# A change to a kernel

A Trainium2 kernel in Tile for eight cores. Each change is traced through the code before it is run; then its result is given, and at the end why.

## The inputs

From the reference program:

~~~python
kernel_name = 'mk_seq_preln_d1_jaxref_r4_77cb8c'
_drawn_inputs = setup_float32
def setup_float32(seed: int=0):
    np.random.seed(seed)
    _w = jnp.asarray
    def _L0_attn_setup():
        import jax, jax.numpy as jnp
        import numpy as np
        BLOCK = 64
        EPS = 1e-06
        def _silu(x):
            return x * jax.nn.sigmoid(x)
        key = jax.random.key(0)
        k1, k2, k3, k4 = jax.random.split(key, 4)
        embed_dim, hidden_dim = (512, 512)
        b, n, h = (2, 1024, 16)
        x = jax.random.normal(k1, (b, n, embed_dim), dtype=jnp.float32)
        slope_rate = jax.random.uniform(k2, (h, 1, 1), dtype=jnp.float32, minval=0.01, maxval=1.0)
        W_qkvu = jax.random.normal(k3, (4 * hidden_dim, embed_dim), dtype=jnp.float32) / np.sqrt(embed_dim)
        W_out = jax.random.normal(k4, (embed_dim, hidden_dim), dtype=jnp.float32) / np.sqrt(hidden_dim)
        return {'x': x, 'slope_rate': slope_rate, 'W_qkvu': W_qkvu, 'W_out': W_out}
    _L0_attn_in = _L0_attn_setup()
    def _L0_ffn_setup():
        import jax, jax.numpy as jnp
        import numpy as np
        HIDDEN = 512
        INTER = 1408
        B, S = (2, 512)
        def _ternary(key, shape):
            return jax.random.randint(key, shape, -1, 2).astype(jnp.float32)
        key = jax.random.key(0)
        ks = jax.random.split(key, 7)
        x = jax.random.normal(ks[0], (B, S, HIDDEN), dtype=jnp.float32)
        gate_w = _ternary(ks[1], (INTER, HIDDEN))
        up_w = _ternary(ks[2], (INTER, HIDDEN))
        down_w = _ternary(ks[3], (HIDDEN, INTER))
        gate_s = jax.random.uniform(ks[4], (INTER,), minval=0.01, maxval=0.1, dtype=jnp.float32)
        up_s = jax.random.uniform(ks[5], (INTER,), minval=0.01, maxval=0.1, dtype=jnp.float32)
        down_s = jax.random.uniform(ks[6], (HIDDEN,), minval=0.01, maxval=0.1, dtype=jnp.float32)
        return {'x': x, 'gate_w': gate_w, 'up_w': up_w, 'down_w': down_w, 'gate_s': gate_s, 'up_s': up_s, 'down_s': down_s}
    _L0_ffn_in = _L0_ffn_setup()
    _d = {'L0_attn_x': _L0_attn_in['x'], 'L0_attn_slope_rate': _L0_attn_in['slope_rate'], 'L0_attn_W_qkvu': _L0_attn_in['W_qkvu'], 'L0_attn_W_out': _L0_attn_in['W_out'], 'L0_ffn_gate_w': _L0_ffn_in['gate_w'], 'L0_ffn_up_w': _L0_ffn_in['up_w'], 'L0_ffn_down_w': _L0_ffn_in['down_w'], 'L0_ffn_gate_s': _L0_ffn_in['gate_s'], 'L0_ffn_up_s': _L0_ffn_in['up_s'], 'L0_ffn_down_s': _L0_ffn_in['down_s']}
    _x0 = _d['L0_attn_x']
    _d['L0_attn_x'] = jax.random.normal(jax.random.fold_in(jax.random.key(0), 1), (4, 1024, 512), dtype=_x0.dtype)
    del _x0
    return _d
def setup_float32(seed=0):
    import zlib
    import numpy as np
    out = dict(_drawn_inputs(seed))
    spreads = {}
    factors = {}
    for name, (base, spread) in spreads.items():
        noise = np.random.default_rng([zlib.crc32(name.encode()), seed]).standard_normal(out[name].shape)
        drawn = base * np.exp(spread * noise) if base else spread * noise
        out[name] = jnp.asarray(drawn.astype(out[name].dtype))
    for name, factor in factors.items():
        out[name] = (out[name] * factor).astype(out[name].dtype)
    return out
def setup_inputs():
    return {k: jnp.asarray(v).astype(jnp.bfloat16) for k, v in setup_float32(0).items()}
~~~

## The kernel

This version passes the check below.

~~~python
from contextlib import ExitStack
from concourse import bass, mybir
from concourse.libnrt import PhysicalAddress, logical_to_physical_core_id
from concourse.replica_groups import get_dma_mask_from_physical
BF = mybir.dt.bfloat16
F32 = mybir.dt.float32
ALU = mybir.AluOpType
ACT = mybir.ActivationFunctionType
POOL = mybir.EngineType.Pool
SP = mybir.EngineType.SP
ALL8 = ("core_a", "core_b", "hbm")
ARMS = 256
ENGINES = {mybir.EngineType.PE, mybir.EngineType.Activation, mybir.EngineType.DVE, POOL, SP}
def input_shard_spec():
    return {
        "L0_attn_x": (("core_a", "core_b"), "hbm", None),
        "L0_attn_W_out": (ALL8, None),
        "L0_ffn_gate_w": (None, ("core_b", "hbm")),
        "L0_ffn_up_w": (None, ("core_b", "hbm")),
        "L0_ffn_down_w": (ALL8, None),
        "L0_ffn_down_s": (ALL8,),
    }
def peer_of(arm, rank):
    logical = arm.logical - arm.logical % 8 + rank
    phys = logical_to_physical_core_id(logical, arm.node_id_4)
    return PhysicalAddress.from_phys(phys, arm.node_id_4)
def kernel(tc, ins, outs):
    nc = tc.nc
    out = outs[0]
    x_in = ins["L0_attn_x"]
    slope = ins["L0_attn_slope_rate"]
    wqkvu = ins["L0_attn_W_qkvu"]
    wout = ins["L0_attn_W_out"]
    gw, uw, dw = ins["L0_ffn_gate_w"], ins["L0_ffn_up_w"], ins["L0_ffn_down_w"]
    gs, us, ds_ = ins["L0_ffn_gate_s"], ins["L0_ffn_up_s"], ins["L0_ffn_down_s"]
    with ExitStack() as es:
        cp = es.enter_context(tc.sbuf_pool(name="const", bufs=1))
        wp = es.enter_context(tc.sbuf_pool(name="work", bufs=4))
        pool = es.enter_context(tc.psum_pool(name="ps", bufs=1))
        pp, sp, st = [0, 1, 2], [3, 4, 5, 6], [7]
        def ct(shape, dt, name, tag=None):
            return cp.tile(shape, dt, name=name, tag=tag or name)
        def ps(dt=F32, ring=pp):
            b = ring.pop(0)
            ring.append(b)
            return pool.tile([128, 512 if dt == F32 else 1024], dt, name="ps", tag=f"b{b}")
        ev1 = ct([128, 8, 768], BF, "ev1")
        ev2 = ct([128, 8, 1664], BF, "ev2")
        ev3 = ct([128, 8, 704], BF, "ev3")
        mine1 = ct([128, 768], BF, "mine1")
        mine2 = ct([128, 1664], BF, "mine2")
        mine3 = ct([128, 704], BF, "mine3")
        sin = ct([128, 128], BF, "sin")
        pieces = [(0, 0, 512), (1, 0, 512), (2, 0, 512), (3, 0, 256), (3, 256, 256)]
        gath = [ct([128, 8, n], BF, f"gath{i}") for i, (_, _, n) in enumerate(pieces)]
        nc.gpsimd.memset(sin[:], 0.0)
        cc = es.enter_context(
            tc.collective(
                replica_groups=[list(range(8))],
                shared_outs=[ev1[:], ev2[:], ev3[:], sin[:]] + [g[:] for g in gath],
                sems=5 + len(pieces),
            )
        )
        s_w1, s_w2, s_w3, s_st, s_l2, *s_g = cc.sems
        es.enter_context(tc.manual_schedule(engines=ENGINES))
        groups = "R p f -> S p R f"
        wz = ct([128, 512], BF, "wz")
        nc.vector.memset(wz[:], 0.0)
        pw = ps(ring=st)
        def warm_pe(n):
            for _ in range(n):
                nc.tensor.matmul(pw[:], lhsT=wz[:, 0:128], rhs=wz[:], start=True, stop=True)
        warm_pe(9)
        nhalf = ct([128, 1], F32, "nhalf")
        nc.vector.memset(nhalf[:], -0.5)
        ones = ct([128, 1], BF, "ones")
        nc.vector.memset(ones[:], 1.0)
        warm = ct([128, 1], F32, "warm")
        nc.scalar.activation(warm[:], nhalf[:], ACT.Exp)
        xs = ct([128, 4, 512], BF, "xs")
        xv = x_in[0].rearrange("(t p) f -> p t f", p=128)
        wk_n = ct([128, 4, 512], BF, "wk_n")
        wq_n = ct([128, 512], BF, "wq_n")
        kview = wqkvu[512:1024, :].rearrange("(m p) f -> p m f", p=128)
        slb = ct([128, 16], BF, "slb")
        fd = ct([16, 256], BF, "fd")
        mask = ct([128, 16, 128], BF, "mask")
        dtab = ct([128, 4, 130], BF, "dtab")
        vu = ct([128, 512], BF, "vu")
        wqs = ct([64, 512], BF, "wqs")
        nc.sync.dma_start(xs[:, 0, :], xv[:, 0, :])
        nc.sync.dma_start(
            slb[:], slope[:, :, :].rearrange("h a b -> (h a b)").partition_broadcast(128)
        )
        nc.sync.dma_start(xs[:, 1, :], xv[:, 1, :])
        nc.sync.dma_start(wk_n[:, 1:3, :], kview[:, 1:3, :])
        nc.sync.dma_start(xs[:, 2:4, :], xv[:, 2:4, :])
        for arm in tc.SwitchCoreId([SP], n=ARMS):
            r = arm.logical % 8
            nc.sync.dma_start(vu[:], wqkvu[1024 + r * 128 : 1152 + r * 128, :])
            for h in range(2):
                nc.sync.dma_start(
                    wqs[32 * h : 32 * h + 32, :],
                    wqkvu[384 * h : 384 * h + 256, :].rearrange("(g r i) f -> g r i f", g=2, r=8)[:, r, :, :])
        nc.sync.dma_start(wk_n[:, 3, :], kview[:, 3, :])
        ident = ct([128, 128], BF, "ident")
        nc.gpsimd.memset(ident[:], 0.0)
        nc.gpsimd.affine_select(
            out=ident[:], in_=ident[:], compare_op=ALU.not_equal, fill=1.0,
            base=0, pattern=[[-1, 128]], channel_multiplier=1,
        )
        dist = ct([16, 129], F32, "dist")
        nc.gpsimd.iota(dist[:], pattern=[[-1, 129]], base=128, channel_multiplier=0,
                       allow_small_or_imprecise_dtypes=True)
        nc.gpsimd.memset(fd[:, 129:256], 0.0)
        nslh = ct([16, 1], F32, "nslh")
        slsq = ct([16, 16], F32, "slsq")
        nc.vector.scalar_tensor_tensor(slsq[:], slb[0:16, :], -1.0, ident[0:16, 0:16],
                                       ALU.mult, ALU.mult, accum_out=nslh[:])
        nc.scalar.activation(fd[:, 0:129], dist[:], ACT.Exp, scale=nslh[:])
        fdd = tc.dram_tile([16, 256], BF, name="fdd")
        nc.sync.dma_start(fdd[:], fd[:])
        nc.sync.dma_start(wq_n[:], wqkvu[256:384, :])
        gu_n = ct([128, 11, 128], BF, "gu_n")
        wo_n = ct([64, 512], BF, "wo_n")
        nc.sync.dma_start(wo_n[:], wout[:, :])
        dw_n = ct([64, 1408], BF, "dw_n")
        gus = ct([22, 128], BF, "gus")
        dsc = ct([64, 1], BF, "dsc")
        def load_mask(g0, g1):
            src = fdd[:]
            nc.sync.dma_start(
                mask[:, 4 * g0 : 4 * g1, :],
                bass.AP(src.tensor, src.offset + 4 * g0 * 256 + 1,
                        [[1, 128], [256, 4 * (g1 - g0)], [1, 128]]))
        load_mask(2, 3)
        src = fdd[:]
        for j in range(4):
            nc.sync.dma_start(
                dtab[32 * j : 32 * j + 32, :, :],
                bass.AP(src.tensor, src.offset + j * 256, [[0, 32], [1024, 4], [1, 130]]))
        load_mask(1, 2)
        for arm in tc.SwitchCoreId([SP], n=ARMS):
            r = arm.logical % 8
            nc.sync.dma_start(gu_n[:], (gw if r < 4 else uw)[:, :].rearrange("(j p) f -> p j f", p=128))
        load_mask(3, 4)
        load_mask(0, 1)
        nc.sync.dma_start(dsc[:], ds_[:].unsqueeze(1))
        nc.sync.dma_start(dw_n[:], dw[:, :])
        nc.sync.dma_start(gus[0:11, :], gs[:].rearrange("(j p) -> j p", p=128))
        nc.sync.dma_start(gus[11:22, :], us[:].rearrange("(j p) -> j p", p=128))
        lamh = ct([128, 16], F32, "lamh")
        lam = ct([128, 4, 4], F32, "lam")
        base = ct([128, 16], F32, "base")
        nc.vector.memset(base[:], 0.36787944117144233)
        def chunk_decay():
            nc.gpsimd.tensor_scalar_mul(lamh[:], slb[:], 128.0)
            nc.gpsimd.tensor_tensor(lamh[:], base[:], lamh[:], ALU.pow)
            nc.gpsimd.memset(lam[:, 0, :], 1.0)
            for j in range(4):
                sl_ = slice(32 * j, 32 * j + 32)
                nc.gpsimd.tensor_copy(
                    lam[sl_, 1, :], lamh[:].rearrange("p (g j) -> p j g", j=4)[sl_, j, :])
            for c in (2, 3):
                nc.gpsimd.tensor_tensor(lam[:, c, :], lam[:, c - 1, :], lam[:, 1, :], ALU.mult)
        warm2 = ct([128, 1], F32, "warm2")
        nc.scalar.activation(warm2[:], nhalf[:], ACT.Silu)
        def evac(eng, dst, src):
            if eng == "v":
                nc.vector.tensor_copy(dst, src)
            else:
                nc.scalar.copy(dst, src)
        def transpose4(src, dst, eng, pool=None):
            p = ps(BF, pool or pp)
            for k in range(4):
                nc.tensor.transpose(
                    p[:, k * 128 : k * 128 + 128], src[:, k * 128 : k * 128 + 128], ident[:]
                )
            evac(eng, dst, p[:, 0:512].rearrange("p (k f) -> p k f", k=4))
        def ln_stats(src):
            bn = wp.tile([128, 1, 6], F32, name="bn", tag="bn")
            nc.vector.bn_stats(bn[:, 0, :], src)
            return ln_final(bn)
        def ln_final(bn):
            mv = wp.tile([128, 2], F32, name="mv", tag="mv")
            rs = wp.tile([128, 1], F32, name="rs", tag="rs")
            nc.vector.bn_aggr(mv[:], bn[:])
            nc.gpsimd.tensor_scalar_add(rs[:], mv[:, 1:2], 1e-5)
            nc.gpsimd.tensor_tensor(rs[:], rs[:], nhalf[:], ALU.pow)
            return mv, rs
        def ln_apply(src, mv, rs):
            xn = wp.tile([128, 512], BF, name="xn", tag="xn")
            nc.vector.tensor_scalar(xn[:], src, mv[:, 0:1], rs[:], ALU.subtract, ALU.mult)
            return xn
        xTh = [ct([128, 4, 256], BF, f"xT{h}") for h in range(2)]
        def xT(k, t0, t1):
            return xTh[t0 // 2][:, k, (t0 % 2) * 128 : (t0 % 2 + t1 - t0) * 128]
        def xT_dst(t):
            return xTh[t // 2][:, :, (t % 2) * 128 : (t % 2 + 1) * 128]
        wkT = ct([128, 4, 512], BF, "wkT")
        wqT = [ct([128, 4, 128], BF, f"wqT{g}") for g in range(4)]
        msl = [slice(m * 128, m * 128 + 128) for m in range(4)]
        def transk(m):
            transpose4(wk_n[:, m, :], wkT[:, :, msl[m]], "s", sp)
        s1 = [None] * 4
        s1[0] = ln_stats(xs[:, 0, :])
        s1[1] = ln_stats(xs[:, 1, :])
        xn0 = ln_apply(xs[:, 0, :], *s1[0])
        s1[2] = ln_stats(xs[:, 2, :])
        xn1 = ln_apply(xs[:, 1, :], *s1[1])
        s1[3] = ln_stats(xs[:, 3, :])
        transk(2)
        transpose4(xn0, xT_dst(0), "s")
        transk(1)
        pm = ps(BF)
        for k in range(4):
            nc.tensor.transpose(pm[:, msl[k]], vu[:, msl[k]], ident[:])
        transpose4(xn1, xT_dst(1), "v")
        xn2 = ln_apply(xs[:, 2, :], *s1[2])
        p = pm
        for k in range(4):
            nc.tensor.transpose(p[:, 512 + k * 64 : 576 + k * 64], wqs[:, msl[k]], ident[0:64, 0:64])
        nc.scalar.copy(mine1[:], p[:, 0:768])
        inc1 = cc.remote_dma_broadcast_einops(ev1[:], mine1[:], remote_sem=s_w1, repeat=groups)
        cc.wait_inc(s_w1, inc1, acquire=[ev1[:]])
        transpose4(wq_n, wqT[2][:], "s", sp)
        transk(3)
        xn3 = ln_apply(xs[:, 3, :], *s1[3])
        chunk_decay()
        kT = ct([128, 4, 512], BF, "kT")
        qT = ct([128, 4, 512], BF, "qT")
        qd = ct([128, 4, 512], BF, "qd")
        uT = [ct([128, 4, 256], BF, f"uT{h}") for h in range(2)]
        vN = ct([128, 4, 512], BF, "vN")
        kd = ct([128, 4, 512], BF, "kd")
        def wk_at(g, k):
            return wkT[:, k, msl[g]]
        def wq_at(g, k):
            return wqT[g][:, k, :]
        def gather(dst, n):
            nc.vector.tensor_copy(
                dst.rearrange("p k (r i) -> p r k i", r=8),
                ev1[:, :, 512:768].rearrange("p r (k g i) -> p r g k i", k=4, g=4)[:, :, n, :, :])
        def wq_gather(g):
            gather(wqT[g][:], {0: 0, 1: 1, 3: 2}[g])
        def proj_mm(p, w, g, t0, t1):
            for k in range(4):
                nc.tensor.matmul(p[:, t0 * 128 : t1 * 128], lhsT=w(g, k),
                                 rhs=xT(k, t0, t1), start=k == 0, stop=k == 3)
        def proj(w, dst, g):
            p = ps()
            proj_mm(p, w, g, 0, 2)
            proj_mm(p, w, g, 2, 4)
            nc.scalar.activation(dst[:, g, :], p[:], ACT.Silu)
        def qdecay(g, eng=nc.gpsimd):
            eng.tensor_tensor(
                qd[:, g, :].rearrange("p (c m) -> p c m", c=4),
                qT[:, g, :].rearrange("p (c m) -> p c m", c=4),
                dtab[:, g, 127::-1].unsqueeze(1).to_broadcast([128, 4, 128]), ALU.mult)
        gusT = ct([128, 22], F32, "gusT")
        dsf = ct([64, 1], F32, "dsf")
        dd = ct([64, 64], BF, "dd")
        def share_out():
            p = ps(ring=st)
            for k in range(4):
                nc.tensor.matmul(p[:, k * 64 : k * 64 + 64], lhsT=wo_n[:, msl[k]],
                                 rhs=ident[0:64, 0:64], start=True, stop=True)
            nc.scalar.copy(mine2[:, 1408:1664], p[:, 0:256])
        def share2():
            for j0, j1 in ((0, 6), (6, 11)):
                p = ps(BF)
                for j in range(j0, j1):
                    nc.tensor.transpose(p[:, (j - j0) * 128 : (j - j0) * 128 + 128],
                                        gu_n[:, j, :], ident[:])
                nc.scalar.copy(mine2[:, j0 * 128 : j1 * 128], p[:, 0 : (j1 - j0) * 128])
            inc2 = cc.remote_dma_broadcast_einops(ev2[:], mine2[:], remote_sem=s_w2, repeat=groups,
                                                  local_sem=s_l2)
            cc.wait_inc(s_w2, inc2, acquire=[ev2[:]])
        def ffn_scales():
            p = ps(BF)
            nc.tensor.transpose(p[:, 0:22], gus[:], ident[0:22, 0:22])
            nc.scalar.copy(gusT[:], p[:, 0:22])
        def share3():
            res = []
            for j0, j1 in ((0, 8), (8, 11)):
                p = ps()
                for j in range(j0, j1):
                    nc.tensor.matmul(p[:, (j - j0) * 64 : (j - j0) * 64 + 64],
                                     lhsT=dw_n[:, j * 128 : j * 128 + 128],
                                     rhs=dd[:], start=True, stop=True)
                res.append((p, j0, j1))
            return res
        def send3():
            inc3 = cc.remote_dma_broadcast_einops(ev3[:], mine3[:], remote_sem=s_w3, repeat=groups)
            cc.wait_inc(s_w3, inc3, acquire=[ev3[:]])
        P = [None] * 16
        def scores(g, mid=None):
            banks = [ps(ring=sp) for _ in range(4)]
            for c in range(4):
                for j in range(4):
                    sl_ = slice(32 * j, 32 * j + 32)
                    nc.tensor.matmul(banks[j][:, msl[c]], lhsT=kT[sl_, g, msl[c]],
                                     rhs=qT[sl_, g, msl[c]], start=True, stop=True)
            for j in range(4):
                pt = cp.tile([128, 4, 128], BF, name="P", tag=f"P{4 * g + j}")
                src = banks[j][:].rearrange("p (c m) -> p c m", c=4)
                if j == 3:
                    raw = wp.tile([128, 4, 128], BF, name="raw", tag="raw", bufs=4)
                    nc.scalar.copy(raw[:], src)
                    src = raw[:]
                nc.vector.tensor_tensor(
                    pt[:], src, mask[:, 4 * g + j, ::-1].unsqueeze(1).to_broadcast([128, 4, 128]),
                    ALU.mult)
                P[4 * g + j] = pt
                if mid and j == 1:
                    mid()
        def vproj(t):
            p = ps()
            for k in range(4):
                nc.tensor.matmul(p[:], lhsT=xT(k, t, t + 1), rhs=ev1[:, 0:4, msl[k]],
                                 start=k == 0, stop=k == 3)
            nc.scalar.copy(vN[:, t, :], p[:])
        kdT = ct([128, 4, 512], BF, "kdT")
        def kdecay(g):
            nc.gpsimd.tensor_tensor(
                kdT[:, g, :].rearrange("p (c m) -> p c m", c=4),
                kT[:, g, :].rearrange("p (c m) -> p c m", c=4),
                dtab[:, g, 1:129].unsqueeze(1).to_broadcast([128, 4, 128]), ALU.mult)
        def ktrans(t, ring=pp):
            p = ps(BF, ring)
            for i in range(2):
                for g in range(4):
                    nc.tensor.transpose(p[:, i * 512 + g * 128 : i * 512 + g * 128 + 128],
                                        kdT[:, g, msl[t + i]], ident[:])
            nc.scalar.copy(kd[:, t : t + 2, :], p[:].rearrange("p (t f) -> p t f", t=2))
        pk0, pq0, pk1 = ps(), ps(), ps()
        proj_mm(pk0, wk_at, 2, 0, 2)
        transpose4(xn2, xT_dst(2), "v", sp)
        proj_mm(pk1, wk_at, 1, 0, 2)
        transpose4(xn3, xT_dst(3), "v", sp)
        proj_mm(pq0, wq_at, 2, 0, 2)
        proj_mm(pk0, wk_at, 2, 2, 4)
        nc.scalar.activation(kT[:, 2, :], pk0[:], ACT.Silu)
        proj_mm(pq0, wq_at, 2, 2, 4)
        nc.scalar.activation(qT[:, 2, :], pq0[:], ACT.Silu)
        proj_mm(pk1, wk_at, 1, 2, 4)
        nc.scalar.activation(kT[:, 1, :], pk1[:], ACT.Silu)
        del pk0, pq0, pk1
        L = ct([128, 4, 128], F32, "L")
        fs = ct([128, 128], BF, "fs")
        tmp = ct([128, 128], F32, "tmp")
        def b3(a):
            return a.rearrange("p (g e) -> p g e", g=4)
        pa = None
        def states(c):
            for g in range(4):
                for j in range(4):
                    h = 4 * g + j
                    nc.tensor.matmul(
                        pa[32 * j : 32 * j + 32, c * 128 + g * 32 : c * 128 + g * 32 + 32],
                        lhsT=kd[:, c, h * 32 : h * 32 + 32], rhs=vN[:, c, h * 32 : h * 32 + 32],
                        start=True, stop=True)
        lam1 = lam[:, 1, :].unsqueeze(2).to_broadcast([128, 4, 32])
        def chain_mul(c):
            nc.vector.tensor_tensor(b3(tmp[:]), b3(L[:, c, :]), lam1, ALU.mult)
        def chain(c):
            if c == 0:
                nc.vector.tensor_copy(L[:, 1, :], pa[:, msl[0]])
            else:
                dst = L[:, c + 1, :] if c < 3 else fs[:]
                nc.vector.tensor_tensor(dst, tmp[:], pa[:, msl[c]], ALU.add)
            if c < 3:
                chain_mul(c + 1)
        def uproj(half, g):
            p = ps()
            for k in range(4):
                nc.tensor.matmul(p[:, 0:256], lhsT=ev1[:, 4 + g, msl[k]], rhs=xTh[half][:, k, :],
                                 start=k == 0, stop=k == 3)
            nc.scalar.mul(uT[half][:, g, :], p[:, 0:256], 512.0 ** 0.5)
        kdecay(2)
        kdecay(1)
        share_out()
        scores(2, lambda: wq_gather(1))
        proj(wk_at, kT, 3)
        kdecay(3)
        vproj(0)
        proj(wq_at, qT, 1)
        gather(wkT[:, :, 0:128], 3)
        wq_gather(3)
        wq_gather(0)
        proj(wk_at, kT, 0)
        kdecay(0)
        scores(1)
        proj(wq_at, qT, 3)
        share2()
        qdecay(2)
        qdecay(1)
        ktrans(0, st)
        pa = ps(ring=st)
        vproj(1)
        scores(3)
        qdecay(3)
        states(0)
        chain(0)
        ktrans(2)
        nc.gpsimd.tensor_copy(dsf[:], dsc[:])
        nc.gpsimd.tensor_scalar_mul(dd[:], ident[0:64, 0:64], dsf[:, 0:1])
        vproj(2)
        vproj(3)
        states(1)
        states(2)
        chain(1)
        chain(2)
        proj(wq_at, qT, 0)
        uproj(0, 0)
        states(3)
        chain(3)
        for arm in tc.SwitchCoreId([POOL], n=ARMS):
            r = arm.logical % 8
            if r % 2 == 0:
                to = peer_of(arm, r + 1)
                cc.remote_dma(sin[:], fs[:], remote_sem=s_st, pid=to.pnc, routing_id=to.rid,
                              dma_engine_mask=get_dma_mask_from_physical(arm.pa.phys, to.phys))
            else:
                cc.wait_inc(s_st, 16, acquire=[sin[:]])
        cc.wait_inc(s_l2, nc.gpsimd.remote_dma_broadcast_local_sem_inc,
                    acquire_for_writing=[mine2[:]], block_collective=True)
        qdecay(0, nc.vector)
        scores(0)
        for g in range(1, 4):
            uproj(0, g)
        uproj(1, 0)
        S = ct([128, 4, 128], F32, "S")
        Sb = ct([128, 4, 128], BF, "Sb")
        def scaled_state():
          nc.vector.tensor_tensor(
            S[:, 1:4, :].rearrange("p c (g e) -> p c g e", g=4),
            b3(sin[:]).unsqueeze(1).to_broadcast([128, 3, 4, 32]),
            lam[:, 1:4, :].unsqueeze(3).to_broadcast([128, 3, 4, 32]), ALU.mult)
        def total_state():
          nc.vector.tensor_tensor(Sb[:, 1:4, :], S[:, 1:4, :], L[:, 1:4, :], ALU.add)
        def part(t, c0, n):
            return t[:].rearrange("p a b -> p (a b)")[:, c0 * 512 : c0 * 512 + n * 4].rearrange(
                "p (a b) -> p a b", a=4)
        uo = [part(wk_n, c, 128) for c in range(4)]
        osq = [mask[:, 4 * c : 4 * c + 4, :] for c in range(4)]
        x1 = ct([128, 4, 512], F32, "x1")
        x2T = [part(wkT, t, 128) for t in range(4)]
        p0a, p0b = ps(ring=sp), ps(ring=st)
        po = [None] + [ps(ring=sp) for _ in range(3)]
        def po_at(c, g):
            if c:
                return po[c][:, msl[g]]
            return (p0a if g < 2 else p0b)[:, msl[g % 2]]
        def av(c):
            for g in range(4):
                for j in range(4):
                    h = 4 * g + j
                    nc.tensor.matmul(po_at(c, g)[32 * j : 32 * j + 32],
                                     lhsT=vN[:, c, h * 32 : h * 32 + 32], rhs=P[h][:, c, :],
                                     start=g == 0 or (c == 0 and g == 2), stop=False)
        def inter(c):
            for g in range(4):
                for j in range(4):
                    sl_ = slice(32 * j, 32 * j + 32)
                    nc.tensor.matmul(po_at(c, g)[sl_],
                                     lhsT=(Sb[:, c, :] if c else sin[:])[sl_, g * 32 : g * 32 + 32], rhs=qd[sl_, g, msl[c]],
                                     start=False, stop=g == 3 or (c == 0 and g == 1),
                                     tile_position=(32 * j, 32 * j))
        def halves(c):
            if c:
                return [(slice(0, 4), po[c][:].rearrange("p (g m) -> p g m", g=4))]
            return [(slice(0, 2), p0a[:, 0:256].rearrange("p (g m) -> p g m", g=2)),
                    (slice(2, 4), p0b[:, 0:256].rearrange("p (g m) -> p g m", g=2))]
        def square(c, h=0):
            gs_, pv = halves(c)[h]
            nc.scalar.activation(osq[c][:, gs_, :], pv, ACT.Square)
        def gated(c, h=0):
            gs_, pv = halves(c)[h]
            nc.vector.tensor_tensor(uo[c][:, gs_, :], pv, uT[c // 2][:, gs_, msl[c % 2]], ALU.mult)
        rmss = [None] * 4
        def rms(t):
            pr = ps()
            for g in range(4):
                nc.tensor.matmul(pr[:, 0:1], lhsT=osq[t][:, g, :], rhs=ones[:],
                                 start=g == 0, stop=g == 3)
            r = wp.tile([128, 1], F32, name="rms", tag="rms")
            nc.vector.tensor_scalar_add(r[:], pr[:, 0:1], 512e-6)
            nc.gpsimd.tensor_tensor(r[:], r[:], nhalf[:], ALU.pow)
            rmss[t] = r
        lnd = [None] * 4
        def outproj(t, c0=0, n=512, pool=None):
            p = ps(ring=pool or pp)
            for g in range(4):
                a = 1408 + g * 64
                nc.tensor.matmul(p[:, 0:n], lhsT=uo[t][:, g, :],
                                 rhs=ev2[:, c0 // 64 : (c0 + n) // 64, a : a + 64],
                                 start=g == 0, stop=g == 3)
            return p
        def resid(t, p, c0=0, n=512):
            nc.vector.scalar_tensor_tensor(x1[:, t, c0 : c0 + n], p[:, 0:n], rmss[t][:],
                                           xs[:, t, c0 : c0 + n], ALU.mult, ALU.add)
        def stats2(t):
            lnd[t] = ln_stats(x1[:, t, :])
        def ln2(t):
            lnd[t] = ln_apply(x1[:, t, :], *lnd[t])
        def ln2_act(t):
            mv, rs = lnd[t]
            xn = wp.tile([128, 512], BF, name="xn", tag="xn")
            nb = wp.tile([128, 1], F32, name="nb", tag="nb")
            nc.gpsimd.tensor_tensor(nb[:], mv[:, 0:1], rs[:], ALU.mult)
            nc.gpsimd.tensor_scalar_mul(nb[:], nb[:], -1.0)
            nc.scalar.activation(xn[:], x1[:, t, :], ACT.Identity, bias=nb[:], scale=rs[:])
            lnd[t] = xn
        def trans2(t):
            transpose4(lnd[t], x2T[t], "s")
        av(0)
        av(1)
        scaled_state()
        inter(0)
        gated(0, 0)
        square(0, 1)
        gated(0, 1)
        square(0, 0)
        total_state()
        uproj(1, 1)
        ffn_scales()
        rms(0)
        q0a = outproj(0, 0, 256, st)
        q0b = outproj(0, 256, 256)
        inter(1)
        square(1)
        av(2)
        inter(2)
        square(2)
        av(3)
        inter(3)
        square(3)
        bn0 = wp.tile([128, 2, 6], F32, name="bn0", tag="bn0")
        resid(0, q0a, 0, 256)
        nc.vector.bn_stats(bn0[:, 0, :], x1[:, 0, 0:256])
        resid(0, q0b, 256, 256)
        nc.vector.bn_stats(bn0[:, 1, :], x1[:, 0, 256:512])
        lnd[0] = ln_final(bn0)
        gated(1)
        uproj(1, 2)
        uproj(1, 3)
        shares = share3()
        ln2(0)
        rms(1)
        gated(2)
        transpose4(lnd[0], x2T[0], "s", st)
        p1a = outproj(1, 0, 256, sp)
        p1b = outproj(1, 256, 256, sp)
        gated(3)
        for p, j0, j1 in shares:
            nc.scalar.copy(mine3[:, j0 * 64 : j1 * 64], p[:, 0 : (j1 - j0) * 64])
        send3()
        sp.insert(2, 7)
        hd = [ct([128, 11, 128], BF, f"hd{t}") for t in range(4)]
        def gate_up(t, j):
            p = ps(ring=pp if t == 0 and j in (3, 4) else sp)
            for w in range(2):
                for k in range(4):
                    nc.tensor.matmul(p[:, msl[w]],
                                     lhsT=ev2[:, 4 * w + k, j * 128 : j * 128 + 128],
                                     rhs=x2T[t][:, k, :], start=k == 0, stop=k == 3)
            sg = wp.tile([128, 128], BF, name="sg", tag="sg")
            nc.scalar.activation(sg[:], p[:, 0:128], ACT.Silu, scale=gusT[:, j : j + 1])
            nc.vector.scalar_tensor_tensor(hd[t][:, j, :], p[:, 128:256], gusT[:, 11 + j : 12 + j],
                                           sg[:], ALU.mult, ALU.mult)
        pend = {}
        ov = out[:, :, :].rearrange("b (h t p) f -> p t (b h) f", h=2, t=4)
        def down(i):
            t, c0, n = pieces[i]
            p = ps()
            for j in range(11):
                nc.tensor.matmul(p[:, 0:n], lhsT=hd[t][:, j, :],
                                 rhs=ev3[:, c0 // 64 : (c0 + n) // 64, j * 64 : j * 64 + 64],
                                 start=j == 0, stop=j == 10)
                if t < 3 and j == 6:
                    trans2(t + 1)
            y = wp.tile([128, n], BF, name="y", tag=f"y{i}", bufs=1)
            nc.vector.tensor_tensor(y[:], p[:, 0:n], x1[:, t, c0 : c0 + n], ALU.add)
            for arm in tc.SwitchCoreId([POOL, SP], n=ARMS):
                r = arm.logical % 8
                to = peer_of(arm, 0)
                if r != 0:
                    cc.remote_dma(gath[i][:, r, :], y[:], remote_sem=s_g[i], pid=to.pnc,
                                  routing_id=to.rid,
                                  dma_engine_mask=get_dma_mask_from_physical(arm.pa.phys, to.phys))
                else:
                    n_in = 0
                    for q in range(1, 8):
                        n_in += bin(get_dma_mask_from_physical(
                            peer_of(arm, q).phys, arm.pa.phys)).count("1")
                    cc.wait_inc(s_g[i], n_in, acquire=[gath[i][:]])
                    nc.sync.dma_start(ov[:, t, 0, c0 : c0 + n], y[:])
                    nc.sync.dma_start(ov[:, t, 1:8, c0 : c0 + n], gath[i][:, 1:8, :])
        for t in range(4):
            for j in range(11):
                gate_up(t, j)
                n = t + 1
                if 0 < t < 3 and j == 0:
                    rms(n)
                elif 0 < t < 3 and j == 1:
                    pend[n] = outproj(n)
                elif t == 0 and j == 1:
                    resid(1, p1a, 0, 256)
                elif t == 0 and j == 2:
                    resid(1, p1b, 256, 256)
                elif 0 < t < 3 and j == 2:
                    resid(n, pend.pop(n))
                elif t < 3 and j == (4 if t else 3):
                    stats2(n)
                elif t < 3 and j == 8:
                    ln2_act(n)
            down(t)
        down(4)
~~~

## The check

Each version is built for the chip and then run in the instruction-level simulator with its race detector on. The run must end, and the outputs must be finite and agree with the reference within bounds. A version can fail by a data race, a semaphore race, a deadlock, NaN or inf, wrong values, a read of memory that it has not written, or a refusal by the build. The simulator fills memory that was never written with NaN and refuses most reads of bytes that still belong to an earlier tile. Tile gives a tile its slot at its first write; tiles of one tag take their slots in the order in which the code first writes them, while other ready work may be reordered; a deadlock over slots is found when the kernel is built.

## Change 1, to the kernel above

~~~diff
--- before.py
+++ after.py
@@ -102,7 +102,6 @@
                 nc.sync.dma_start(
                     wqs[32 * h : 32 * h + 32, :],
                     wqkvu[384 * h : 384 * h + 256, :].rearrange("(g r i) f -> g r i f", g=2, r=8)[:, r, :, :])
-        nc.sync.dma_start(wk_n[:, 3, :], kview[:, 3, :])
         ident = ct([128, 128], BF, "ident")
         nc.gpsimd.memset(ident[:], 0.0)
         nc.gpsimd.affine_select(
@@ -120,6 +119,7 @@
         nc.scalar.activation(fd[:, 0:129], dist[:], ACT.Exp, scale=nslh[:])
         fdd = tc.dram_tile([16, 256], BF, name="fdd")
         nc.sync.dma_start(fdd[:], fd[:])
+        nc.sync.dma_start(wk_n[:, 3, :], kview[:, 3, :])
         nc.sync.dma_start(wq_n[:], wqkvu[256:384, :])
         gu_n = ct([128, 11, 128], BF, "gu_n")
         wo_n = ct([64, 512], BF, "wo_n")
@@ -339,6 +339,8 @@
         proj_mm(pk1, wk_at, 1, 0, 2)
         transpose4(xn3, xT_dst(3), "v", sp)
         proj_mm(pq0, wq_at, 2, 0, 2)
+        pk3 = ps(ring=st)
+        proj_mm(pk3, wk_at, 3, 0, 2)
         proj_mm(pk0, wk_at, 2, 2, 4)
         nc.scalar.activation(kT[:, 2, :], pk0[:], ACT.Silu)
         proj_mm(pq0, wq_at, 2, 2, 4)
@@ -381,7 +383,9 @@
         kdecay(1)
         share_out()
         scores(2, lambda: wq_gather(1))
-        proj(wk_at, kT, 3)
+        proj_mm(pk3, wk_at, 3, 2, 4)
+        nc.scalar.activation(kT[:, 3, :], pk3[:], ACT.Silu)
+        del pk3
         kdecay(3)
         vproj(0)
         proj(wq_at, qT, 1)
~~~

### Trace

1. Hunks in order.
 - Hunks 1 and 2 move the DMA of `wk_n[:, 3, :]` on the SP queue from before the `ident` setup to after `nc.sync.dma_start(fdd[:], fd[:])`.
 - Hunk 3 adds `pk3 = ps(ring=st)` (fp32 [128,512], one bank) and `proj_mm(pk3, wk_at, 3, 0, 2)`, which writes columns 0..255 from `wkT[:, :, 384:512]` and `xTh[0]`.
 - Hunk 4 replaces `proj(wk_at, kT, 3)`, which took a `pp` bank, by the second half into `pk3`, the Silu into `kT[:, 3, :]`, and `del pk3`.

2. Moved load. Could SP now wait for something that itself waits for `wk_n[:, 3, :]`? The DMA sits behind the `fdd` store, which needs `fd[:, 0:129]` from the Exp activation and `fd[:, 129:256]` from a GpSimd memset. The Exp needs `dist` (GpSimd) and `nslh` (Vector, from `slb` and `ident`). `slb` is the second SP load, ahead of everything here. On ScalarE the Exp stands before the evacuation in `transk(3)`, the first consumer chain of `wk_n[:, 3, :]`. On TensorE nothing before `transk(3)` feeds `fd`. The chain has no loop, so the move costs time only.

3. Writers before readers for the new early matmuls. `proj_mm(pk3, wk_at, 3, 0, 2)` reads `wkT[:, k, 384:512]`, filled by `transk(3)`, which is issued earlier. The later `gather(wkT[:, :, 0:128], 3)` touches only columns 0..127. `xT(k, 0, 2)` is `xTh[0][:, k, 0:256]`, filled by the transposes of `xn0` and `xn1`. The second half reads `xTh[1]`, filled from `xn2` and `xn3`. All bytes have a writer.

4. Accumulation bits. First half: four matmuls into columns 0..255, start at k=0. Second half: start at k=0 into 256..511. The PSUM page of the Trainium skill says a starting matmul clears the written-bits of the whole bank but leaves data alone. The first half's sum is finished at its k=3, so the later clear does not spoil it. The halves would be sound if nothing else came to the bank between them.

5. Does anything else come to that bank? `st` is `[7]`, so `ring.pop(0)` then `append` always yields 7, and every `ps(ring=st)` carries tag `b7` in a pool with `bufs=1`. First trips of `b7` in code order:
 - `pw`: written by `warm_pe(9)`, never used again, so its slot can be released.
 - `pk3`: first written at hunk 3.
 - `share_out()`: `p = ps(ring=st)`, first written by `nc.tensor.matmul(p[:, k * 64 : k * 64 + 64], lhsT=wo_n[:, msl[k]], ...)`.
 - `ktrans(0, st)`, then `pa`, later.
 
 The call `share_out()` stands after `kdecay(1)` and before `scores(2, ...)`. The second half of `pk3` and its Silu stand after `scores(2, ...)`. So the third tenant arrives while the second still has accesses ahead.

6. What frees slot 7 for `share_out`? A tile's release depends on all its accessors. The last accessor of `pk3` is `nc.scalar.activation(kT[:, 3, :], pk3[:], ACT.Silu)`, which needs `proj_mm(pk3, wk_at, 3, 2, 4)`. On TensorE the order is: pk3 half one, pk0/pq0/pk1 second halves, `share_out` matmuls, 16 score matmuls, pk3 half two. The `share_out` matmul at k=0 waits for the release; the release waits for the Silu; the Silu waits for pk3 half two; that half stands behind the `share_out` matmul on the same engine.

7. Can the scheduler lift half two over `share_out`? Half two and the Silu depend on nothing in `share_out`, so a free reordering would untie the knot. But the kernel enters `tc.manual_schedule(engines=ENGINES)`, and `ENGINES` names PE, Activation, DVE, Pool and SP. By that name the written order is kept on all five, PE included. The definition of `manual_schedule` is not printed; this reading rests on its name and argument. Under it the cycle of step 6 is closed, on every schedule.

8. Remaining places. `pp` loses one allocation, so its rotation shifts by one for later tiles. `vproj(0)` now takes the bank that `proj` for group 3 took, b0, last held by `pk0`, whose Silu is earlier. Rotation alone brings no second open tenant there. `kdecay(3)` and `scores(3)` still follow the Silu in code. `del pk3` removes a Python name and comes after the blocked point.

9. Weighing. The load move, the operands and the written-bits all close. The sole bank of `st` gets a new tile between the two halves of `pk3`, with the release lying behind the waiter on TensorE. The expected end is a slot deadlock, found at build. The remaining doubt is whether the scheduler would still reorder TensorE work.

Verdict before the run: it deadlocks (chance of passing: 6 in 100).

### Result

The version deadlocked.

~~~text
concourse.bass_interp.DeadlockException: Deadlock detected!
Tile ps_1384 (needed by I-1385, InstMatmult from kernel.py::266) is waiting for a slot of tag 'b7' of pool 'ps' (bufs=1); all of that tag's slots are held by ps_1359.
If the tiles on a line above must be live at the same time, raise bufs= for their tag or give some of them another tag.
Core 0, ins I-1386, InstMatmult from kernel.py::266 deadlocked waiting for instruction I-1385, InstMatmult from kernel.py::266 to start in instruction I-1386
Core 0, ins I-1387, InstMatmult from kernel.py::266 deadlocked waiting for instruction I-1385, InstMatmult from kernel.py::266 to start in instruction I-1387
Core 0, ins I-1389, InstTensorCopy from kernel.py::268 deadlocked waiting for instruction I-1387, InstMatmult from kernel.py::266 to complete in instruction I-1389
Core 0, ins I-1389, InstTensorCopy from kernel.py::268 deadlocked waiting for instruction I-1386, InstMatmult from kernel.py::266 to complete in instruction I-1389
Core 0, ins I-1389, InstTensorCopy from kernel.py::268 deadlocked waiting for instruction I-1385, InstMatmult 
~~~

## Trying a fix

Steps 5 to 7 found this fault: ps_1384, first written by I-1385, is the `share_out` tile; ps_1359, holding 'b7', is `pk3`. A repair must put the Silu of `pk3` ahead of `share_out()`; moving that call keeps the early half on `st`.

~~~diff
--- before.py
+++ after.py
@@ -382,9 +382,9 @@
         kdecay(2)
         kdecay(1)
-        share_out()
         scores(2, lambda: wq_gather(1))
         proj_mm(pk3, wk_at, 3, 2, 4)
         nc.scalar.activation(kT[:, 3, :], pk3[:], ACT.Silu)
         del pk3
+        share_out()
         kdecay(3)
         vproj(0)
~~~

On 'b7' the tenants now follow one another: `pw`, `pk3`, `share_out`, `ktrans(0, st)`, `pa`, each with its last access written before the next tile's first write. The columns 1408 to 1663 of `mine2` are still written before the broadcast in `share2()`. The `pp` rotation has one tile fewer, but `pk0` is read before `vproj(0)` takes its bank. No space is added. The remaining risk is a second fault behind the moved load, which step 2 makes unlikely. Chance of passing: 92 in 100.

The patched version passed the check.

The run confirms that the slot cycle is gone; it did not run on a chip. The patch cures the fault and keeps the early half of `pk3` and the moved load, neither tested alone. It gives up issuing `share_out()` before `scores(2, ...)`. "A repair must put the Silu of `pk3` ahead of `share_out()`" is too strong: that order is one way to keep the two tiles apart on b7 (calling `share_out()` before the first write of `pk3` is another), and it is not needed if they do not share b7.

## Why change 1 failed

The deciding rule comes from the message and the language: with one slot, the next tile of a tag can be written only after every access of the tile that holds the slot. Before the change, `p = ps(ring=st)` in `share_out` followed only `pw`, whose matmuls had all been issued and which nothing reads, so no access of the holder stood behind the waiting matmul.

On a chip. The build stops while the instructions are being ordered, so no program exists and nothing reaches a chip.

The trace in hindsight. The forecast was right, and by the real cause. Steps 5 and 6 decided it, and they hold. Recounted: three tiles of `st` (`pw`, `pk3`, the tile of `share_out`) come up to the block, 16 score matmuls lie between `share_out` and half two, and `vproj(0)` would indeed take b0. Step 7 rested on the name `manual_schedule`, whose definition is not printed. The result settles that doubt: half two was not lifted over `share_out`. The moved load of step 2 stays in the patched version, which passes.

To carry over. When a change splits a tile's writes around other calls under a manual schedule, list the later tiles on its tag. Where the tag has one slot, check that no access of the split tile stands behind a later tile's first write on that write's engine, and that none waits, by data or by the written order of its own engine, for that write or for an instruction behind it. With more slots, the check is for the tile that would need the held slot.
